# A change to a kernel

A Trainium2 kernel in raw Bass. Each change is traced through the code before it is run; then its result is given, and at the end why.

## The inputs

From the reference program:

~~~python
kernel_name = 'mk_decoder_postln_d1_seqx_r8_6158b8'
~~~

The reference program's inputs, by name, type and shape:

~~~text
x: float32 [32, 64, 128]
ctx_1024: float32 [32, 64, 128]
L0_attn_in_proj_w: float32 [384, 128]
L0_attn_in_proj_b: float32 [384]
L0_attn_out_proj_w: float32 [128, 128]
L0_attn_out_proj_b: float32 [128]
L0_xattn_Wq: float32 [128, 128]
L0_xattn_bq: float32 [128]
L0_xattn_Wk: float32 [128, 128]
L0_xattn_bk: float32 [128]
L0_xattn_Wv: float32 [128, 128]
L0_xattn_bv: float32 [128]
L0_xattn_Wo: float32 [128, 128]
L0_xattn_bo: float32 [128]
L0_ffn_sW1: float32 [1, 128, 512]
L0_ffn_sb1: float32 [1, 512]
L0_ffn_sW2: float32 [1, 512, 128]
L0_ffn_sb2: float32 [1, 128]
L0_ffn_rW1: float32 [15, 128, 256]
L0_ffn_rb1: float32 [15, 256]
L0_ffn_rW2: float32 [15, 256, 128]
L0_ffn_rb2: float32 [15, 128]
L0_ffn_gW: float32 [128, 15]
L0_ffn_gb: float32 [15]
~~~

## The kernel

This version passes the check below. Parts that the changes do not touch are left out, as marked.

~~~python
from contextlib import ExitStack
import concourse.bass as bass
from concourse import mybir
F32 = mybir.dt.float32
I32 = mybir.dt.int32
BF16 = mybir.dt.bfloat16
ALU = mybir.AluOpType
ACT = mybir.ActivationFunctionType
AX_X = mybir.AxisListType.X
P = 128
E = 128
S, B = 32, 64
T = S * B
NG = T // P
NC = 4
# ... lines 16 to 21 left out
C_ID = 0
# ... lines 23 to 44 left out
NB = 8
# ... lines 46 to 53 left out
def build(nc, x_t, x_n, ctx_k, ctx_v, w_pack, c_pack, b_row, e_w, e_b2, g_w, g_b, k_row, dst_rows, out):
# ... lines 55 to 58 left out
    with ExitStack() as ctx:
# ... lines 60 to 63 left out
        psum = ctx.enter_context(nc.psum_tensor("psum", [P, 8 * 512], F32))
        bank = [psum[:, 512 * i:512 * i + 512] for i in range(8)]
# ... lines 66 to 73 left out
        x_rows = sb("x_rows", [P, NG, E])
# ... lines 75 to 85 left out
        x1_pre = sb("x1_pre", [P, 2, 4, E])
        bn1 = sb("bn1", [P, 2, 4, 6])
        mean_var1 = sb("mean_var1", [P, 2, 4, 2])
# ... lines 89 to 127 left out
        x1 = x_rows
# ... lines 129 to 133 left out
        x2_pre = x1_pre
# ... lines 135 to 157 left out
        acc = x_rows
# ... lines 159 to 177 left out
        ident = consts[:, C_ID:C_ID + P]
# ... lines 179 to 195 left out
        s_x_biased = sem("s_x_biased")
# ... lines 197 to 199 left out
        s_v_rows = sem("s_v_rows")
# ... lines 201 to 215 left out
        s_attn_proj = sem("s_attn_proj")
        s_ln1 = sem("s_ln1")
        s_rstd1 = sem("s_rstd1")
        s_x1 = sem("s_x1")
        s_x1_stored = [sem(f"s_x1_stored{c}") for c in range(2)]
# ... lines 221 to 264 left out
        s_ln3 = sem("s_ln3")
        s_rstd3 = sem("s_rstd3")
        s_rstd3_early = sem("s_rstd3_early")
        s_final = sem("s_final")
        s_final_v = sem("s_final_v")
        s_out = sem("s_out")
        s_ctx = [[sem(f"s_ctx{a}{h}") for h in range(2)] for a in range(2)]
        s_ctx_proj = sem("s_ctx_proj")
        s_ctx_row = sem("s_ctx_row")
        s_ctx_turned = sem("s_ctx_turned")
        s_k_heads2 = sem("s_k_heads2")
        s_v_pairs = sem("s_v_pairs")
        s_x1_loaded = [sem(f"s_x1_loaded{c}") for c in range(NC)]
        s_x1_turned = sem("s_x1_turned")
        s_x1T = sem("s_x1T")
        s_cq_proj = sem("s_cq_proj")
        s_q_row = sem("s_q_row")
        s_q_turned = sem("s_q_turned")
        s_q_heads2 = sem("s_q_heads2")
        s_q_first = sem("s_q_first")
        s_q_first_v = sem("s_q_first_v")
        s_scores2 = sem("s_scores2")
        s_maxes2 = sem("s_maxes2")
        s_shifted2 = sem("s_shifted2")
        s_exps2 = sem("s_exps2")
        s_inv_sums2 = sem("s_inv_sums2")
        s_probs2 = sem("s_probs2")
        s_probs2_v = sem("s_probs2_v")
        s_out_psum = sem("s_out_psum")
        s_out_cols = sem("s_out_cols")
        s_out_rows = sem("s_out_rows")
        s_o_turned = sem("s_o_turned")
        s_o_rowsT = sem("s_o_rowsT")
        s_cross_proj = sem("s_cross_proj")
        s_x1_biased = sem("s_x1_biased")
        s_ln2 = sem("s_ln2")
        s_rstd2 = sem("s_rstd2")
        s_nmean2 = sem("s_nmean2")
        s_x2 = sem("s_x2")
        block = ctx.enter_context(nc.Block(no_gpsimd_drain=True))
        SP = mybir.EngineType.SP
        SCALE1 = float(D) ** -0.5
        SCALE2 = float(E) ** -0.5
        CTX_EARLY = 5
        LAST_BANK = (7, 1, 2, 3)
        NORM_V = 14
        CHAIN_BANK = (5, 4, 5, 4)
        RELOAD_LAG = 9
        RELOAD_LAST = 57
        SUMS_AT = (39, 48, 57)
        ROOTS_AFTER = 53
        SHARED_TILES = (8, 14, 20, 26)
        SHARED_BANK = (6, 6, 5, 4)
        def reload_y(queue, c):
            for k in range(TOPK):
                queue.dma_start(routed_y[k][:, 4 * c:4 * c + 4, :],
                                y_tok[NT * P:NT * P + TOPK * T, :].rearrange("(k p g) e -> k p g e", g=NG, p=P)[k][:, 4 * c:4 * c + 4, :]
                                ).then_inc(s_y_loaded[c] if c < NC - 1 else s_y_last[k], 16)
        def ln3_steps(c):
            return 2 * min(c, NC - 2) + 3 * max(c - (NC - 2), 0)
        def tile_of(m, what):
            return t_data[m // 32 * 32 + what:m // 32 * 32 + what + 1, m % 32:m % 32 + 4]
        def tile_weights(t):
            return stage[:, t % NS, :]
        def shared_bank(k, a):
            return bank[2 * (k % 2) + a]
        def store(queue, c, i):
            dst = out.rearrange("(j c n) (h b) e -> c (n h) b j e", j=PAIRS, c=NC, h=2)[c, i, :, :, :]
            queue.dma_start(dst, acc[:, 4 * c + i, :]).then_inc(s_out, 16)
        @block.sync
        def _(sp):
            sp.dma_start(weights[:, 0:2 * E], w_pack[:, 0:2 * E]).then_inc(s_w_qk, 16)
            sp.dma_start(xT[:, 0:512], x_t[:, 0:512]).then_inc(s_xT[0], 16)
            sp.dma_start(weights[:, 2 * E:4 * E], w_pack[:, 2 * E:4 * E]).then_inc(s_w_vo, 16)
            for c in range(1, NC):
                sp.dma_start(xT[:, 512 * c:512 * c + 512], x_t[:, 512 * c:512 * c + 512]).then_inc(s_xT[c], 16)
            sp.dma_start(weights[:, 4 * E:8 * E], w_pack[:, 4 * E:8 * E]).then_inc(s_w_cross, 16)
            def ctx_loaded(a, h):
                dst, src = ((ctxT_k, ctx_k), (ctxT_v, ctx_v))[h]
                sp.dma_start(dst[:, 2 * a:2 * a + 2, :, :], src[:, 2 * a:2 * a + 2, :, :]).then_inc(s_ctx[a][h], 16)
            ctx_loaded(0, 0)
            sp.dma_start(bias_rows[:, :], b_row.partition_broadcast(P)).then_inc(s_bias_rows, 16)
            def v_stored(c):
                sp.wait_ge(s_v_rows, c + 1)
                sp.dma_start(v_scr.rearrange("(g p) e -> p g e", p=P)[:, 4 * c:4 * c + 4, :],
                             v_rows[:, 4 * c:4 * c + 4, :]).then_inc(s_v_stored[c], 16)
            def v_by_batch(c):
                sp.wait_ge(s_v_stored[c], 16)
                for g in range(4):
# ... lines 354 to 360 left out
            sp.dma_start(x_rows[:, :, :], x_n).then_inc(s_x_rows, 16)
# ... lines 362 to 373 left out
            for c in range(NC):
                sp.wait_ge(s_x1, 4 * c + 4)
                sp.dma_start(x1_scr.rearrange("(g p) e -> p g e", p=P)[:, 4 * c:4 * c + 4, :],
                             x1_pre[:, c % 2, :, :]).then_inc(s_x1_stored[c % 2], 16)
            for c in range(2):
                sp.wait_ge(s_x1_stored[c], 16 * NC // 2)
# ... lines 380 to 449 left out
        def _(pe):
# ... lines 451 to 454 left out
            def proj_v(c):
# ... lines 456 to 458 left out
                if c >= 2:
                    pe.wait_ge(s_v_rows, c - 1)
# ... lines 461 to 476 left out
            def proj_k(c):
                pe.wait_ge(s_xT[c], 16)
                if c >= 1:
                    pe.wait_ge(s_k_heads, c)
                first = P if c == 0 else 0
                pe.matmul(bank[1][:, first:512], weights[:, W_K:W_K + E], xT[:, 512 * c + first:512 * c + 512],
                          start=True, stop=True).then_inc(s_k_proj, 1)
            def proj_start():
                pe.wait_ge(s_xT[0], 16)
                pe.matmul(bank[4][:, 0:P], weights[:, W_Q:W_Q + E], xT[:, 0:P], start=True, stop=True).then_inc(s_first_proj, 1)
                pe.matmul(bank[5][:, 0:P], weights[:, W_K:W_K + E], xT[:, 0:P], start=True, stop=True).then_inc(s_first_proj, 1)
            def scores(g):
                c, j = g // 4, g % 4
                if g == 0:
                    pe.wait_ge(s_prep, 2)
                if g == 0:
                    pe.wait_ge(s_q_start, 1)
                    pe.wait_ge(s_k_start, 1)
                else:
                    pe.wait_ge(s_q_heads, c + 1)
                    pe.wait_ge(s_k_heads, c + 1)
                if g >= 2:
                    pe.wait_ge(s_exps, g - 1)
                for b in range(4):
                    o = 128 * j + 32 * b
                    mm = pe.matmul(bank[2 + g % 2][:, 128 * b:128 * b + 128], q_heads[:, c % 2, 4 * j + b, :],
                                   k_heads[:, c % 2, :, o:o + 32], start=(b == 0), stop=False, skip_group_check=True)
                mm.then_inc(s_scores, 1)
            def subtract_max(g):
                pe.wait_ge(s_maxes, g + 1)
                pe.matmul(bank[2 + g % 2][:, :], neg_id[:, :], maxes[:, g % 2, :].unsqueeze(2).broadcast_to([P, 16, 32]),
                          start=False, stop=True, skip_group_check=True).then_inc(s_shifted, 1)
            def weighted(g):
                pe.wait_ge(s_probs_turned, g + 1)
                pe.wait_ge(s_v_blocks[g // 4], 64)
                if g >= 2:
                    pe.wait_ge(s_head_out, g - 1)
                for b in range(4):
                    for h in range(4):
                        o = 128 * b + 32 * h
                        mm = pe.matmul(bank[4 + g % 2][32 * h:32 * h + 32, 32 * b:32 * b + 32],
# ... lines 518 to 532 stand in the diff
                    pe.wait_ge(s_w_cross, 16)
                if i in (0, 1, 4, 5):
                    pe.wait_ge(s_ctx[o // 2][h], 16)
                bk = bank[0]
                if i < CTX_EARLY - 1:
                    bank0_free()
                    bank0_reader[0] = (s_ctx_row, i + 1)
                else:
                    bk = bank[5]
                    if i == CTX_EARLY - 1:
                        pe.wait_ge(s_head_out, NG)
                    else:
                        pe.wait_ge(s_ctx_row, i)
                src = (ctxT_k, ctxT_v)[h]
                w = (X_K, X_V)[h]
                for j in range(4):
                    mm = pe.matmul(bk[:, E * j:E * j + E], src[:, o, j, :], weights[:, w:w + E], start=True, stop=True)
                mm.then_inc(s_ctx_proj, 1)
            def x1_turned(c):
                if c == NC - 1:
                    pe.wait_ge(s_k_heads, NC)
                    pe.wait_ge(s_exps, NG)
                for j in range(4):
                    pe.wait_ge(s_x1, 4 * c + j + 1)
                    bk = bank[LAST_BANK[j] if c == NC - 1 else 6 + c % 2]
                    mm = pe.transpose(bk[:, P * j:P * j + P], x1_pre[:, c % 2, j, :], ident)
                    if j == 3 or c == NC - 1:
                        mm.then_inc(s_x1_turned, 1)
            def proj_cq(o):
                if o == 0:
                    pe.wait_ge(s_q_heads, NC)
                    pe.wait_ge(s_k_heads, NC)
                    pe.wait_ge(s_ctx_row, CTX_EARLY - 1)
                    pe.wait_ge(s_exps, NG)
                    pe.wait_ge(s_head_out, NG)
                    pe.wait_ge(s_x1T, NC)
                if o >= 1:
                    pe.wait_ge(s_q_row, o)
                for j in range(4):
                    mm = pe.matmul(bank[4][:, E * j:E * j + E], x1T_room[:, 512 * o + P * j:512 * o + P * j + P],
                                   weights[:, X_Q:X_Q + E], start=True, stop=True)
                mm.then_inc(s_cq_proj, 1)
            def scores2(p):
                o, m = p // PAIRS, 2 * (p % PAIRS)
                if o == 0:
                    pe.wait_ge(s_q_first, 1 if p == 0 else 2)
                    pe.wait_ge(s_q_first_v, 1 if p == 0 else 2)
                else:
                    pe.wait_ge(s_q_heads2, o)
                pe.wait_ge(s_k_heads2, o + 1)
                if p >= 2:
                    pe.wait_ge(s_exps2, p - 1)
                for r in range(2):
                    for a in range(2):
                        for n in range(2):
                            cols = slice(64 * (m + n), 64 * (m + n) + 64)
                            mm = pe.matmul(bank[2 * (p % 2) + a][64 * n:64 * n + 64, 256 * r:256 * r + 256],
                                           k_heads2[64 * a:64 * a + 64, r, o, cols], q_heads2[64 * a:64 * a + 64, o % 2, cols, :],
                                           start=(r == 0), stop=False, skip_group_check=True)
                mm.then_inc(s_scores2, 1)
            def subtract_max2(p):
                pe.wait_ge(s_maxes2, p + 1)
                for k in range(2):
                    mm = pe.matmul(bank[2 * (p % 2) + k], neg_id[:, :], maxes2[:, p % 2, :].unsqueeze(1).unsqueeze(3).broadcast_to([P, 2, B, 4]),
                                   start=False, stop=True, skip_group_check=True)
                mm.then_inc(s_shifted2, 1)
            def weighted2(p):
# ... lines 600 to 614 left out
            chain_reader = {4: (s_q_row, OCT), 5: (s_ctx_row, 2 * OCT)}
# ... lines 616 to 621 left out
            def orow_turned(c):
                pe.wait_ge(s_out_rows, c + 1)
                bk = chain_bank(c, (s_o_rowsT, c + 1))
                for h in range(2):
                    for n in range(2):
                        j = 2 * n + h
                        r = 512 * h + 256 * n + P * h
                        mm = pe.transpose(bk[:, P * j:P * j + P], out_rows[:, c % 2, r:r + P], ident)
# ... lines 630 to 636 left out
            def x2_turned(c):
                pe.wait_ge(s_x2, 4 * c + 4)
                bk = chain_bank(c, (s_x2T, c + 1))
                for j in range(4):
                    mm = pe.transpose(bk[:, P * j:P * j + P], x2[:, 4 * c + j, :], ident)
# ... lines 642 to 660 left out
            def gates_turned(h):
# ... lines 662 to 664 left out
                pe.transpose(bank[7][:, P * h:P * h + P], gates[:, 8 * h:8 * h + 8, :].rearrange("p g e -> p (g e)"),
                             ident).then_inc(s_gates_turned, 1)
# ... lines 667 to 677 left out
            def shared_out(c, j):
                if j == 0:
# ... lines 680 to 684 left out
                        pe.wait_ge(s_acc, 1)
                    if c == 2:
                        pe.wait_ge(s_selected, NC - 1)
                    if c == NC - 1:
                        pe.wait_ge(s_ends, 2)
                    pe.matmul(bank[SHARED_BANK[c]][:, :], gatesT[:, c // 2, :], b2_blocks[:, c % 2, :], start=True, stop=False,
                              skip_group_check=True)
                o = bank[SHARED_BANK[c]][:, E * j:E * j + E]
                for k in range(2 * c, 2 * c + 2):
                    for a in range(2):
                        mm = pe.matmul(o, h_shared[c % 2][:, k % 2, a, P * j:P * j + P],
                                       expert_w[:, NE + k % 2, FE + E * a:FE + E * a + E], start=False,
                                       stop=(k % 2 == 1 and a == 1), skip_group_check=True)
                if j == 3:
                    mm.then_inc(s_shared_out, 1)
            proj_start()
            proj_q(0)
            proj_k(0)
            scores(0)
            proj_v(0)
            scores(1)
            subtract_max(0)
            proj_q(1)
            subtract_max(1)
            proj_k(1)
            scores(2)
            proj_v(1)
            subtract_max(2)
            scores(3)
            proj_ctx(0)
            subtract_max(3)
            proj_v(2)
            scores(4)
            proj_ctx(1)
            weighted(0)
            proj_v(3)
            subtract_max(4)
            proj_q(2)
            scores(5)
            scores(6)
            weighted(1)
# ... lines 726 to 731 stand in the diff
            subtract_max(6)
            subtract_max(7)
            out_proj(1)
            proj_ctx(3)
            weighted(3)
            scores(8)
            out_proj(2)
            proj_q(3)
            out_proj(3)
            weighted(4)
            subtract_max(8)
            scores(9)
            scores(10)
            weighted(5)
# ... lines 746 to 751 stand in the diff
            weighted(7)
            subtract_max(11)
            out_proj(5)
            scores(12)
            out_proj(6)
            out_proj(7)
            scores(13)
            subtract_max(12)
            weighted(8)
            subtract_max(13)
            weighted(9)
            scores(14)
            x1_turned(0)
# ... lines 765 to 770 stand in the diff
            subtract_max(15)
            x1_turned(1)
            weighted(12)
            out_proj(10)
# ... lines 775 to 780 stand in the diff
            out_proj(14)
            out_proj(15)
            proj_ctx(4)
            x1_turned(2)
            x1_turned(3)
            proj_ctx(5)
            proj_cq(0)
            proj_ctx(6)
            proj_cq(1)
            scores2(0)
            scores2(1)
            subtract_max2(0)
            proj_cq(2)
            subtract_max2(1)
            scores2(2)
            scores2(3)
            proj_cq(3)
            subtract_max2(2)
            weighted2(0)
            proj_ctx(7)
            subtract_max2(3)
            scores2(4)
            scores2(5)
            weighted2(1)
            weighted2(2)
            subtract_max2(4)
            subtract_max2(5)
            weighted2(3)
            scores2(6)
            orow_turned(0)
            scores2(7)
            out_proj2(0)
            subtract_max2(6)
            weighted2(4)
            weighted2(5)
            scores2(8)
            subtract_max2(7)
            scores2(9)
            x2_turned(0)
            subtract_max2(8)
            logits(0)
# ... lines 822 to 882 left out
            def tile_turned(t):
# ... lines 884 to 886 left out
                pe.transpose(bank[t % 2][:, 0:P], x_tile[:, t % NB, 0:E], ident).then_inc(s_tile_turned, 1)
# ... lines 888 to 920 left out
        def _(act):
# ... lines 922 to 952 left out
            def u_out(g):
                act.wait_ge(s_head_psum, g + 1)
                if g >= 2:
                    act.wait_ge(s_attn_proj, g - 1)
# ... lines 957 to 959 left out
            act.mul(neg_id[:, :], ident, -1.0).then_inc(s_prep, 1)
            act.wait_ge(s_prep, 2)
            def v_out(c):
                act.wait_ge(s_v_proj, c + 1)
                act.copy(v_rows[:, 4 * c:4 * c + 4, :].rearrange("p g e -> p (g e)"), bank[6 + c % 2][:, :]).then_inc(s_v_rows, 1)
            def x1T_by_octet(c):
                if c == NC - 1:
                    for j in range(4):
                        act.wait_ge(s_x1_turned, c + j + 1)
                        a = act.copy(x1T_out[:, c, :, j, :, :],
                                     bank[LAST_BANK[j]][:, P * j:P * j + P].rearrange("p (t o n) -> p n t o", t=16, o=OCT))
                    a.then_inc(s_x1T, 1)
                    return
                act.wait_ge(s_x1_turned, c + 1)
# ... lines 974 to 976 left out
                a.then_inc(s_x1T, 1)
# ... lines 978 to 1185 left out
            for i in range(NT + 1):
                if i < NT:
# ... lines 1188 to 1191 left out
                    for a in range(2):
                        ins = act.activation(h_tile[:, t % 2, a, :], bank[2 + t % 2][:, P * a:P * a + P], ACT.Gelu,
                                             bias=tile_weights(t)[:, EW - 2 + a:EW - 1 + a])
                    ins.then_inc(s_h_tile, 1)
# ... lines 1196 to 1215 left out
        def _(dve):
# ... lines 1217 to 1230 left out
            def k_masked_first():
                dve.wait_ge(s_prep, 2)
                dve.wait_ge(s_first_proj, 2)
                for h in range(4):
                    ins = dve.tensor_scalar(k_heads[:, 0, h, 0:P], bank[5][:, 0:P], m_h4[:, h:h + 1], bias_k_masked[:, h:h + 1],
                                            ALU.mult, ALU.add)
                ins.then_inc(s_k_start, 1)
                dve.wait_ge(s_k_proj, 1)
                for h in range(4):
                    ins = dve.tensor_scalar(k_heads[:, 0, h, P:512], bank[1][:, P:512], m_h4[:, h:h + 1],
                                            bias_k_masked[:, h:h + 1], ALU.mult, ALU.add)
                ins.then_inc(s_k_heads, 1)
            def ctx_out(i):
                o, h = i // 2, i % 2
                if i == 0:
                    dve.wait_ge(s_bias_rows, 16)
                dve.wait_ge(s_ctx_proj, i + 1)
                if i >= 2:
                    dve.wait_ge(s_ctx_turned, i - 1)
                bk = bank[0] if i < CTX_EARLY - 1 else bank[5]
                if h == 0:
                    dve.tensor_tensor(ctx_row[:, 0, :].rearrange("p (j h d) -> p j h d", j=16, h=4),
                                      bk.rearrange("p (h j d) -> p j h d", h=4, j=16),
                                      bias_rows[:, R_XK:R_XK + E].rearrange("p (j d) -> p j d", d=D).unsqueeze(2)
                                      .broadcast_to([P, 16, 4, D]), ALU.add).then_inc(s_ctx_row, 1)
                else:
                    dve.tensor_tensor(ctx_row[:, 1, :].rearrange("p (k d j) -> p k d j", k=2, d=D),
                                      bk.rearrange("p (k j d) -> p k d j", k=2, d=D),
                                      bias_rows[:, R_XV:R_XV + 2 * E].rearrange("p (j d) -> p d j", d=D).unsqueeze(1)
                                      .broadcast_to([P, 2, D, 32]), ALU.add).then_inc(s_ctx_row, 1)
            def ctx_turned(i):
                o, h = i // 2, i % 2
                dve.wait_ge(s_ctx_row, i + 1)
                if o >= 2:
                    if h == 0:
                        dve.wait_ge(s_k_heads2, o - 1)
                    else:
                        dve.wait_ge(s_v_pairs, o - 1)
                dve.transpose((kT, v_turned)[h][:, o % 2, :], ctx_row[:, h, :]).then_inc(s_ctx_turned, 1)
            def row_max(g):
                dve.wait_ge(s_scores, g + 1)
                if g >= 2:
                    dve.wait_ge(s_shifted, g - 1)
                with nc.allow_low_precision(reason="any shift near the maximum serves the softmax"):
                    dve.tensor_reduce(maxes[:, g % 2, :], bank[2 + g % 2][:, :].rearrange("p (a t) -> p a t", t=S),
                                      AX_X, ALU.max).then_inc(s_maxes, 1)
            def row_sum(g):
                dve.wait_ge(s_exps, g + 1)
                dve.tensor_reduce(prob_sums[:, g % 2, :], probs[:, g % 3, :].rearrange("p (a t) -> p a t", t=S),
                                  AX_X, ALU.add).then_inc(s_inv_sums, 1)
                dve.wait_ge(s_inv_sums, 2 * (g + 1) - 1)
                if g >= 2:
                    dve.wait_ge(s_probs, g - 1)
                dve.reciprocal(inv_sums[:, g % 2, :], prob_sums[:, g % 2, :]).then_inc(s_inv_sums, 1)
            def turn(g):
                dve.wait_ge(s_probs, g + 1)
# ... lines 1287 to 1314 stand in the diff
                if o >= 1:
                    dve.wait_ge(s_q_turned, o)
                dve.tensor_tensor(q_row.rearrange("p (j h d) -> p j h d", j=16, h=4),
                                  bank[4].rearrange("p (h j d) -> p j h d", h=4, j=16),
                                  bias_rows[:, R_XQ:R_XQ + E].rearrange("p (j d) -> p j d", d=D).unsqueeze(2)
                                  .broadcast_to([P, 16, 4, D]), ALU.add).then_inc(s_q_row, 1)
            def q_turned(o):
                dve.wait_ge(s_q_row, o + 1)
                if o == 2:
                    dve.wait_ge(s_q_first, 2)
                    dve.wait_ge(s_q_first_v, 2)
                if o == 3:
                    dve.wait_ge(s_q_heads2, 1)
                dve.transpose(qT[:, o % 2, :], q_row).then_inc(s_q_turned, 1)
            def q_masked_first(ms):
                dve.wait_ge(s_q_turned, 1)
                for h in range(2, 4):
                    ins = dve.tensor_scalar(q_heads2[:, 0, 64 * ms.start:64 * ms.stop, h].rearrange("p (m t) -> p m t", t=B),
                                            qT[:, 0, :].rearrange("p (t m) -> p m t", m=8)[:, ms, :], m_h4[:, h:h + 1],
                                            None, ALU.mult)
                ins.then_inc(s_q_first_v, 1)
            def o_turned(o):
                dve.wait_ge(s_out_cols, PAIRS * (o + 1))
                if o >= 2:
                    dve.wait_ge(s_o_turned, o - 1)
                for h in range(2):
                    half = slice(512 * h, 512 * h + 512)
                    ins = dve.transpose(out_rows[:, o % 2, half].rearrange("p (n j d) -> p j n d", n=4, j=16),
                                        out_cols[:, o % 2, half].rearrange("p (j n d) -> p j n d", n=4, j=16))
                ins.then_inc(s_out_rows, 1)
            def head_max(p):
                dve.wait_ge(s_scores2, p + 1)
                if p >= 2:
                    dve.wait_ge(s_shifted2, p - 1)
                with nc.allow_low_precision(reason="any shift near the maximum serves the softmax"):
                    dve.tensor_reduce(maxes2[:, p % 2, :],
                                      psum[:, 1024 * (p % 2):1024 * (p % 2) + 1024].rearrange("p (g t x) -> p t g x", g=4, x=4),
                                      mybir.AxisListType.XY, ALU.max).then_inc(s_maxes2, 1)
            def head_sum(p):
                dve.wait_ge(s_exps2, p + 1)
                dve.tensor_reduce(prob_sums2[:, p % 2, :], probs2[:, p % 3, :].rearrange("p (t h) -> p t h", t=B),
                                  AX_X, ALU.add).then_inc(s_inv_sums2, 1)
# ... lines 1357 to 1367 left out
            def ln2_stats(c):
# ... lines 1369 to 1372 left out
                dve.tensor_tensor(x2_pre[:, c % 2, :, :].rearrange("p g e -> p (g e)"), bank[CHAIN_BANK[c]],
                                  x1[:, 4 * c:4 * c + 4, :].rearrange("p g e -> p (g e)"), ALU.add).then_inc(s_ln2, 1)
                dve.wait_ge(s_ln2, 4 * c + 1)
                for j in range(4):
                    ins = dve.bn_stats(bn2[:, c % 2, j, :], x2_pre[:, c % 2, j, :])
                ins.then_inc(s_ln2, 1)
                dve.wait_ge(s_ln2, 4 * c + 2)
                for j in range(4):
                    ins = dve.bn_aggr(mean_var2[:, c % 2, j, 0:2], bn2[:, c % 2, j, :])
                ins.then_inc(s_ln2, 1)
                dve.wait_ge(s_ln2, 4 * c + 3)
                dve.tensor_reduce(rstd2[:, c % 2, :], mean_var2[:, c % 2, :, 1:3], AX_X, ALU.add).then_inc(s_ln2, 1)
# ... lines 1385 to 1389 left out
            def routed(ins):
                step[0] += 1
                ins.then_inc(s_routed, 1)
                dve.wait_ge(s_routed, step[0])
            def route_top(c):
# ... lines 1395 to 1398 left out
                dve.tensor_tensor(route_in[:, :, 0:NE], bank[CHAIN_BANK[c]][:, 0:64].rearrange("p (g e) -> p g e", e=16)[:, :, 0:NE],
                                  router_b[:, :].unsqueeze(1).broadcast_to([P, 4, NE]), ALU.add).then_inc(s_logits_shifted, 1)
                dve.wait_ge(s_logits_shifted, 2 * c + 1)
                for g in range(4):
                    ins = dve.max(route_in[:, g, NE:NE + 8], route_in[:, g, 0:NE])
                routed(ins)
                for g in range(4):
                    ins = dve.max_index(top_experts[:, g, :], route_in[:, g, NE:NE + 8], route_in[:, g, 0:NE])
                routed(ins)
# ... lines 1408 to 1410 left out
                with nc.allow_low_precision(reason="zeros and ones"):
                    routed(dve.tensor_reduce(chosen[:, 4 * c:4 * c + 4, :], o4.rearrange("p g k e -> p g e k"), AX_X, ALU.add))
                with nc.allow_low_precision(reason="small whole numbers"):
                    routed(dve.tensor_reduce(chosen_sum[:, :], chosen[:, 4 * c:4 * c + 4, :].rearrange("p g e -> p e g"), AX_X, ALU.add))
                    dve.tensor_tensor(carry[:, c + 1, :], carry[:, c, :], chosen_sum[:, :], ALU.add).then_inc(s_chosen, 1)
                dve.tensor_tensor(route_exp[:, :, :], route_in[:, :, 0:NE + TOPK],
                                  route_in[:, :, NE:NE + 1].broadcast_to([P, 4, NE + TOPK]), ALU.subtract).then_inc(s_logits_shifted, 1)
            def route_slots(c):
# ... lines 1419 to 1423 left out
                with nc.allow_low_precision(reason="whole numbers below 2**24"):
                    dve.tensor_reduce(slot[:, 12 * c:12 * c + 12], selected[:, :, :], AX_X, ALU.add).then_inc(s_slots, 1)
            def route_gates(c):
# ... lines 1427 to 1429 left out
                routed(dve.tensor_reduce(lsc, route_exp[:, :, 0:NE], AX_X, ALU.add))
# ... lines 1431 to 1439 left out
                dve.tensor_copy(run_data[:, 1, :], row_consts[:, K_RUN:K_END])
                dve.tensor_scalar(carry[:, 0, :], row_consts[:, K_BASE:K_BASE + NE], 1.0 / P, None, ALU.mult).then_inc(s_router_ready, 1)
                dve.wait_ge(s_head_psum, NG)
                dve.tensor_copy(payloads[:, :, :, E + 1].bitcast(I32),
                                result_rows[:, 0:NG * TOPK].rearrange("p (g k) -> p g k", k=TOPK)).then_inc(s_router_ready, 1)
                dve.wait_ge(s_router_ready, 5)
            def shared_result(c):
                dve.wait_ge(s_shared_out, c + 1)
                dve.scalar_tensor_tensor(out=acc[:, 4 * c:4 * c + 4, :],
                                         in0=x2[:, 4 * c:4 * c + 4, :], scalar=2.0,
                                         in1=bank[SHARED_BANK[c]].rearrange("p (g e) -> p g e", e=E),
                                         op0=ALU.mult, op1=ALU.add).then_inc(s_acc, 1)
            k_masked_first()
            row_max(0)
            row_max(1)
            row_sum(0)
            row_sum(1)
            turn(0)
            row_max(2)
            turn(1)
            row_max(3)
            row_sum(2)
            ctx_out(0)
            ctx_turned(0)
            row_sum(3)
            ctx_out(1)
            turn(2)
            row_max(4)
            row_max(5)
            row_sum(4)
            ctx_turned(1)
            turn(3)
            row_max(6)
            turn(4)
            row_sum(5)
            row_max(7)
            ctx_out(2)
            ctx_turned(2)
            row_sum(6)
            ctx_out(3)
            row_sum(7)
# ... lines 1481 to 1487 stand in the diff
            row_sum(8)
            row_max(10)
            turn(7)
            ln1_apply(0)
            row_sum(9)
            turn(8)
            row_max(11)
            turn(9)
# ... lines 1496 to 1502 stand in the diff
            row_sum(12)
            turn(11)
            ln1_apply(1)
            row_max(14)
            row_sum(13)
            row_max(15)
            turn(12)
            row_sum(14)
# ... lines 1511 to 1520 stand in the diff
            ln1_apply(3)
            router_ready()
            ctx_turned(4)
            ctx_out(5)
            q_out(0)
            q_turned(0)
            ctx_turned(5)
            q_masked_first(slice(0, 2))
            q_out(1)
            q_masked_first(slice(2, 8))
            ctx_out(6)
            head_max(0)
            head_max(1)
            q_turned(1)
            ctx_turned(6)
            head_sum(0)
            q_out(2)
            head_max(2)
            head_sum(1)
            head_max(3)
            q_turned(2)
            head_sum(2)
            head_sum(3)
            head_max(4)
            head_max(5)
            ctx_out(7)
            q_out(3)
            head_sum(4)
            o_turned(0)
            head_sum(5)
            head_max(6)
            head_max(7)
            ln2_stats(0)
            head_sum(6)
            ln2_mean(0)
            ctx_turned(7)
            head_max(8)
            head_sum(7)
            head_max(9)
            q_turned(3)
# ... lines 1561 to 1611 left out
            routed(dve.tensor_reduce(flat, by_level, AX_X, ALU.add))
            routed(dve.tensor_scalar(flat, flat, 1.0, None, ALU.add))
            for c in range(NL):
                ins = dve.tensor_tensor(by_expert[:, c, :, :], totals[:, c, :].unsqueeze(1).broadcast_to([P, NE, NE]),
                                        row_consts[:, K_L:K_FIRST].rearrange("p (e j) -> p e j", j=NE), ALU.mult)
            routed(ins)
            routed(dve.tensor_reduce(more_sum[:, 1:NL + 1, :], by_expert, AX_X, ALU.add))
# ... lines 1619 to 1621 left out
            dve.tensor_scalar(t_late[:, :], used_f[:, 0:NB], 16.0, None, ALU.add).then_inc(s_late, 1)
            routed(dve.tensor_tensor(run_end[:, :, :], run_end[:, :, :],
                                     more_sum[:, 0:NL, NE - 1:NE].broadcast_to([P, NL, NE]), ALU.add))
            dve.tensor_scalar(run_over[:, 1:RUNS + 1], run_end[:, :, :].rearrange("p c e -> p (c e)"), place, None, ALU.is_le)
            routed(dve.tensor_tensor(totals[:, :, :], totals[:, :, :], run_end[:, :, :], ALU.subtract))
            routed(dve.scalar_tensor_tensor(out=run_data[:, 0, 0:RUNS].rearrange("p (c e) -> p c e", c=NL), in0=totals[:, :, :],
                                            scalar=float(P), in1=row_consts[:, K_BASE:K_BASE + NE].unsqueeze(1)
                                            .broadcast_to([P, NL, NE]), op0=ALU.mult, op1=ALU.add))
# ... lines 1630 to 1632 left out
            routed(dve.tensor_reduce(tile_data[:, 0:2], run_data[:, :, :], AX_X, ALU.add))
            routed(dve.scalar_tensor_tensor(out=tile_data[:, 0:1], in0=place, scalar=float(P), in1=tile_data[:, 0:1],
                                            op0=ALU.mult, op1=ALU.add))
# ... lines 1636 to 1661 left out
            def tiles_landed():
                routed(dve.tensor_copy(done_count[:, :], more_sum[0:1, NL - 1:NL + 1, NE - 1]))
                for n in range(2):
                    routed(dve.tensor_scalar(used_f[:, :], row_consts[0:1, K_T:K_T + TABLE], done_count[:, n:n + 1], 16.0,
                                             ALU.is_lt, ALU.mult))
                    with nc.allow_low_precision(reason="whole numbers below 2**24"):
                        ins = dve.tensor_reduce(t_landed[0:1, n, :], used_f[:, :].rearrange("p (j k) -> p k j", k=NB), AX_X, ALU.add)
                    if n == 0:
                        routed(ins)
                ins.then_inc(s_landed, 1)
            def added(c, k):
# ... lines 1673 to 1680 left out
                dve.tensor_tensor(acc[:, 4 * c:4 * c + 4, :], acc[:, 4 * c:4 * c + 4, :],
                                  routed_y[k][:, 4 * c:4 * c + 4, :], ALU.add).then_inc(s_y_sum, 1)
            def sum_stats(c):
                dve.wait_ge(s_y_sum, 4 * c + TOPK)
                for j in range(4):
                    ins = dve.bn_stats(bn3[:, 4 * c + j, :], acc[:, 4 * c + j, :])
                ins.then_inc(s_y_sum, 1)
                dve.wait_ge(s_y_sum, 4 * c + TOPK + 1)
                for j in range(4):
                    ins = dve.bn_aggr(mean_var3[:, 4 * c + j, :], bn3[:, 4 * c + j, :])
                ins.then_inc(s_ln3, 1)
                dve.wait_ge(s_ln3, ln3_steps(c) + 1)
                dve.tensor_scalar(var_eps3[:, 4 * c:4 * c + 4], mean_var3[:, 4 * c:4 * c + 4, 1], EPS, None, ALU.add).then_inc(s_ln3, 1)
# ... lines 1694 to 1696 left out
            def sum_mean(c0, c1, root):
# ... lines 1698 to 1702 left out
                routed(dve.scalar_tensor_tensor(out=rstd3[:, gs], in0=newton3[:, gs], scalar=1.5, in1=rstd3[:, gs],
                                                op0=ALU.add, op1=ALU.mult))
                dve.scalar_tensor_tensor(out=nmean3[:, gs], in0=mean_var3[:, gs, 0], scalar=-1.0,
                                         in1=rstd3[:, gs], op0=ALU.mult, op1=ALU.mult).then_inc(s_nmean3, 1)
            def sum_applied(first, count, root):
                dve.wait_ge(s_nmean3, root)
                for g in range(first, first + count):
                    dve.tensor_scalar(acc[:, g, :], acc[:, g, :], rstd3[:, g:g + 1], nmean3[:, g:g + 1],
                                      ALU.mult, ALU.add).then_inc(s_final_v, 1)
# ... lines 1712 to 1715 left out
            for t in range(NT):
                xinT_out(t)
                if t == 3:
                    shared_result(2)
                if t == SHARED_TILES[-1] + 2:
                    shared_result(NC - 1)
                if t % 4 == 1:
                    tile_rows(t - 1)
                for c in range(NC - 1):
                    if t - SUMS_AT[c] in (0, 1, 2):
                        added(c, t - SUMS_AT[c])
                    if t == SUMS_AT[c] + 3:
                        sum_stats(c)
                if NS <= t + 2 < NT:
                    expert_of = expert_staged(t + 2, expert_of)
            dve.wait_ge(s_rstd3_early, NC - 2)
            gs = slice(0, 4 * (NC - 2))
            dve.scalar_tensor_tensor(out=nmean3[:, gs], in0=mean_var3[:, gs, 0], scalar=-1.0, in1=rstd3[:, gs],
                                     op0=ALU.mult, op1=ALU.mult).then_inc(s_nmean3, 1)
            sum_applied(0, 4 * (NC - 2), 1)
            added(NC - 1, 0)
            added(NC - 1, 1)
            sum_mean(NC - 2, NC - 1, 1)
            added(NC - 1, 2)
            sum_stats(NC - 1)
            sum_mean(NC - 1, NC, 2)
            sum_applied(4 * (NC - 1), 2, 3)
        @block.gpsimd
        def _(pool):
            pool.memset(v_blocks[:, B // 4:B, :].rearrange("p b e -> p (b e)"), 0.0).then_inc(s_v_zero, 1)
            pool.memset(minus_half[:, :], -0.5)
            def x_biased(c):
                if c == 0:
                    pool.wait_ge(s_x_rows, 16)
                    pool.wait_ge(s_bias_rows, 16)
                pool.tensor_tensor(x_rows[:, 4 * c:4 * c + 4, :], x_rows[:, 4 * c:4 * c + 4, :],
                                   bias_rows[:, R_BO:R_BO + E].unsqueeze(1).broadcast_to([P, 4, E]), ALU.add).then_inc(s_x_biased, 1)
            def normalise(g):
                pool.wait_ge(s_inv_sums, 2 * (g + 1))
                pool.tensor_tensor(probs[:, g % 3, :].rearrange("p (a t) -> p a t", t=S),
# ... lines 1756 to 1762 stand in the diff
            def normalise2(p):
                pool.wait_ge(s_inv_sums2, 2 * (p + 1))
                pool.tensor_tensor(probs2[:, p % 3, :].rearrange("p (t h) -> p t h", t=B),
                                   probs2[:, p % 3, :].rearrange("p (t h) -> p t h", t=B),
                                   inv_sums2[:, p % 2, :].unsqueeze(2).broadcast_to([P, B, 16]), ALU.mult).then_inc(s_probs2, 1)
            def x1_biased(c):
                pool.wait_ge(s_x1_loaded[c], 32)
                pool.tensor_tensor(x1[:, 4 * c:4 * c + 4, :], x1[:, 4 * c:4 * c + 4, :],
                                   bias_rows[:, R_XO:R_XO + E].unsqueeze(1).broadcast_to([P, 4, E]), ALU.add).then_inc(s_x1_biased, 1)
            def rsqrt2(c):
                pool.wait_ge(s_ln2, 4 * (c + 1))
                pool.tensor_tensor(rstd2[:, c % 2, :], rstd2[:, c % 2, :], minus_half[:, :], ALU.pow).then_inc(s_rstd2, 1)
            def scatter(first, count):
                for n in range(first, first + count):
                    g, k = n // TOPK, n % TOPK
                    if n % 12 == 0:
                        pool.wait_ge(s_slots, g // 4 + 1)
                        pool.wait_ge(s_payload_gates, g // 4 + 1)
                        pool.wait_ge(s_payloads, 2 * (g // 4) + 2)
                    if n == SOON:
                        pool.wait_ge(s_late_rows, 16)
                    pool.indirect_dma_start(out=x_srt, out_offset=bass.IndirectOffsetOnAxis(
                        ap=slot[:, n:n + 1], axis=0), in_=payloads[:, g, k, :], in_offset=None).then_inc(s_scattered if 1 <= n < SOON else s_late_rows, 16)
            normalise(0)
            normalise(1)
            normalise(2)
            normalise(3)
            x_biased(0)
            normalise(4)
            normalise(5)
            x_biased(1)
            normalise(6)
            x_biased(2)
            normalise(7)
            x_biased(3)
            rsqrt1(0)
            normalise(8)
            normalise(9)
            normalise(10)
            normalise(11)
# ... lines 1803 to 1911 left out
~~~

## The check

Each version is built for the chip and then run in the instruction-level simulator with its race detector on. The run must end, and the outputs must be finite and agree with the reference within bounds. A version can fail by a data race, a semaphore race, a deadlock, NaN or inf, wrong values, a read of memory that it has not written, or a refusal by the build. The simulator fills memory that was never written with NaN and refuses most reads of bytes that still belong to an earlier tile.

## Change 1, to the kernel above

~~~diff
--- before.py
+++ after.py
@@ -518,15 +518,19 @@
                                        v_blocks[:, 4 * g + b, h:E:4], probs_turned[:, g % 2, o:o + 32],
                                        start=True, stop=True)
                 mm.then_inc(s_head_psum, 1)
+            def x_laid(c):
+                if c == 0:
+                    pe.wait_ge(s_v_rows, NC)
+                if c >= 2:
+                    pe.wait_ge(s_x1T, c - 1)
+                pe.wait_ge(s_x_biased, c + 1)
+                pe.matmul(bank[6 + c % 2][:, :], ident, x_rows[:, 4 * c:4 * c + 4, :].rearrange("p g e -> p (g e)"),
+                          start=True, stop=False, skip_group_check=True)
             def out_proj(g):
                 c, j = g // 4, g % 4
                 pe.wait_ge(s_head_out, g + 1)
-                if g == 0:
-                    pe.wait_ge(s_v_rows, NC)
-                if j == 0 and c >= 2:
-                    pe.wait_ge(s_x1T, c - 1)
                 pe.matmul(bank[6 + c % 2][:, E * j:E * j + E], head_out[:, g % 2, :], weights[:, W_O:W_O + E],
-                          start=True, stop=True).then_inc(s_attn_proj, 1)
+                          start=False, stop=True, skip_group_check=True).then_inc(s_attn_proj, 1)
             def proj_ctx(i):
                 o, h = i // 2, i % 2
                 if i == 0:
@@ -726,6 +730,7 @@
             subtract_max(5)
             proj_k(2)
             weighted(2)
+            x_laid(0)
             out_proj(0)
             scores(7)
             proj_ctx(2)
@@ -746,6 +751,7 @@
             subtract_max(9)
             proj_k(3)
             subtract_max(10)
+            x_laid(1)
             out_proj(4)
             weighted(6)
             scores(11)
@@ -765,6 +771,7 @@
             weighted(10)
             scores(15)
             subtract_max(14)
+            x_laid(2)
             out_proj(8)
             out_proj(9)
             weighted(11)
@@ -775,6 +782,7 @@
             out_proj(11)
             weighted(13)
             weighted(14)
+            x_laid(3)
             out_proj(12)
             out_proj(13)
             weighted(15)
@@ -1287,28 +1295,24 @@
                 if g >= 2:
                     dve.wait_ge(s_head_psum, g - 1)
                 dve.transpose(probs_turned[:, g % 2, :], probs[:, g % 3, :]).then_inc(s_probs_turned, 1)
-            def ln1_added(c):
+            def ln1_stats(c):
                 dve.wait_ge(s_attn_proj, 4 * c + 4)
-                dve.wait_ge(s_x_biased, c + 1)
                 if c >= 2:
                     dve.wait_ge(s_x1, 4 * (c - 1))
-                    dve.wait_ge(s_x1_stored[c % 2], 16 * (c // 2))
-                    dve.wait_ge(s_x1_turned, c - 1)
-                dve.tensor_tensor(x1_pre[:, c % 2, :, :].rearrange("p g e -> p (g e)"), bank[6 + c % 2][:, :],
-                                  x_rows[:, 4 * c:4 * c + 4, :].rearrange("p g e -> p (g e)"), ALU.add).then_inc(s_ln1, 1)
-            def ln1_stats(c):
-                dve.wait_ge(s_ln1, 3 * (c + 1) - 2)
                 for j in range(4):
-                    ins = dve.bn_stats(bn1[:, c % 2, j, :], x1_pre[:, c % 2, j, :])
+                    ins = dve.bn_stats(bn1[:, c % 2, j, :], bank[6 + c % 2][:, E * j:E * j + E])
                 ins.then_inc(s_ln1, 1)
-                dve.wait_ge(s_ln1, 3 * (c + 1) - 1)
+                dve.wait_ge(s_ln1, 2 * (c + 1) - 1)
                 for j in range(4):
                     ins = dve.bn_aggr(mean_var1[:, c % 2, j, :], bn1[:, c % 2, j, :])
                 ins.then_inc(s_ln1, 1)
             def ln1_apply(c):
                 dve.wait_ge(s_rstd1, 2 * (c + 1))
+                if c >= 2:
+                    dve.wait_ge(s_x1_stored[c % 2], 16 * (c // 2))
+                    dve.wait_ge(s_x1_turned, c - 1)
                 for j in range(4):
-                    dve.tensor_scalar(x1_pre[:, c % 2, j, :], x1_pre[:, c % 2, j, :], mean_var1[:, c % 2, j, 0:1],
+                    dve.tensor_scalar(x1_pre[:, c % 2, j, :], bank[6 + c % 2][:, E * j:E * j + E], mean_var1[:, c % 2, j, 0:1],
                                       rstd1[:, c % 2, j:j + 1], ALU.subtract, ALU.mult).then_inc(s_x1, 1)
             def q_out(o):
                 dve.wait_ge(s_cq_proj, o + 1)
@@ -1481,7 +1485,6 @@
             row_max(8)
             turn(5)
             ctx_turned(3)
-            ln1_added(0)
             turn(6)
             ln1_stats(0)
             row_max(9)
@@ -1496,7 +1499,6 @@
             row_sum(10)
             row_sum(11)
             row_max(12)
-            ln1_added(1)
             row_max(13)
             ln1_stats(1)
             turn(10)
@@ -1511,10 +1513,8 @@
             turn(13)
             row_sum(15)
             turn(14)
-            ln1_added(2)
             turn(15)
             ln1_stats(2)
-            ln1_added(3)
             ln1_stats(3)
             ln1_apply(2)
             ctx_out(4)
@@ -1756,7 +1756,7 @@
                                    probs[:, g % 3, :].rearrange("p (a t) -> p a t", t=S),
                                    inv_sums[:, g % 2, :].unsqueeze(2).broadcast_to([P, 16, S]), ALU.mult).then_inc(s_probs, 1)
             def rsqrt1(c):
-                pool.wait_ge(s_ln1, 3 * (c + 1))
+                pool.wait_ge(s_ln1, 2 * (c + 1))
                 pool.tensor_scalar(rstd1[:, c % 2, :], mean_var1[:, c % 2, :, 1], EPS, None, ALU.add).then_inc(s_rstd1, 1)
                 pool.wait_ge(s_rstd1, 2 * (c + 1) - 1)
                 pool.tensor_tensor(rstd1[:, c % 2, :], rstd1[:, c % 2, :], minus_half[:, :], ALU.pow).then_inc(s_rstd1, 1)
~~~

### Trace

1. The diff, hunk by hunk.
- A new PE routine `x_laid(c)` runs an identity matmul of `x_rows[:, 4c:4c+4, :]` into all 512 columns of `bank[6 + c % 2]`, `start=True, stop=False`. It takes over the waits on `s_v_rows` and `s_x1T` and adds `s_x_biased`.
- `out_proj(g)` loses those two waits and writes with `start=False`.
- Four calls of `x_laid` are added, before `out_proj(0)`, `(4)`, `(8)` and `(12)`.
- `ln1_added` goes. `ln1_stats` reads the bank. `ln1_apply` reads the bank, writes `x1_pre`, and takes the `s_x1_stored` and `s_x1_turned` waits.
- The three hunks of DVE calls drop the `ln1_added` calls.
- `rsqrt1` waits for 2 per `c` on `s_ln1` where it waited for 3.

2. Does the accumulation hold? For c=0, `x_laid(0)` with `start=True` clears bank 6's bits and sets all 512 columns. `out_proj(0..3)` then add at columns 0, 128, 256 and 384 with `start=False`. The Trainium skill's PSUM page says a matmul without the first flag adds where the bit is set. No other group starts in bank 6 between `x_laid(0)` and `out_proj(3)` in the printed PE order: `scores` use banks 2 and 3, `weighted` banks 4 and 5, early `proj_ctx` bank 0, `proj_k` bank 1. `proj_q` is left out here. The sum is x + projection, as before.

3. Operands. `ident` serves `pe.transpose` of `x1_pre`, and `x_rows` and `x1_pre` are both made by `sb` with no dtype shown. The moving operand is 512 columns wide and the output 2 KiB, one bank. `bn_stats` and `tensor_scalar` read PSUM on DVE, with one tensor input each, which is legal. The `mean_var1` and `rstd1` scalars do not count as a second input.

4. Semaphore counts. `s_ln1` now rises by 2 per c: stats at 1, 3, 5, 7, aggr at 2, 4, 6, 8. The inner wait is `2 * (c + 1) - 1` = 1, 3, 5, 7, and `rsqrt1` waits for 2, 4, 6, 8. These agree. `s_x1` still rises by 4 per c.

5. Could the new wait on `s_x_biased` lock up? `x_laid(0)` needs `x_biased(0)`, which follows `normalise(3)` and so `row_sum(3)`. On DVE `row_sum(3)` stands before `turn(2)`, which the preceding `weighted(2)` needs anyway. `x_laid(1)` needs `normalise(5)`, whose `subtract_max(5)` was issued earlier on PE. For c=2 and c=3 the needs are `normalise(6)` and `normalise(7)`, earlier still. `x_laid(2)` waits for `s_x1T` >= 1 after `x1_turned(0)`, and `x_laid(3)` for 2 after `x1_turned(1)`. No cycle is visible.

6. Removed waits of `ln1_added`. `s_x1_stored` and `s_x1_turned` protect `x1_pre[:, c % 2]`; the first write of it is now in `ln1_apply`, where both stand. `s_x_biased` moved to PE. The alias `x1 = x_rows` is reloaded after both `s_x1_stored` waits; those imply `s_x1` = 16, hence all `out_proj`, and matmuls complete in program order, so the PE read of `x_rows` is over.

7. What now holds banks 6 and 7 longer? Formerly DVE's last touch of the bank was `ln1_added`, complete before any `s_x1`. Now `ln1_apply` reads `bank[6 + c % 2][:, E * j:E * j + E]` for j = 0..3, each incrementing `s_x1`. The next writer is `x1_turned(c)`: for each j, `pe.wait_ge(s_x1, 4 * c + j + 1)`, then `pe.transpose(bk[:, P * j:P * j + P], ...)`, with `bk` the same bank 6 + c%2 for c < 3. The question is whether PE can write columns 0:128 while DVE still reads 128:256.

8. c=0: `x1_turned(0)` follows `scores(14)`, which waits for `s_exps` >= 13. That needs the shift of g=12, so `s_maxes` >= 13, so `row_max(12)` on DVE, which stands after `ln1_apply(0)`. A retired `row_max(12)` puts all four reads behind. c=1: `x1_turned(1)` follows `subtract_max(15)`, which waits for `s_maxes` >= 16; `row_max(15)` follows `ln1_apply(1)`. Both are closed by other waits.

9. c=2: PE's order is `out_proj(14)`, `out_proj(15)`, `proj_ctx(4)`, `x1_turned(2)`. DVE's is `ln1_stats(2)`, `ln1_stats(3)`, `ln1_apply(2)`, `ctx_out(4)`. `proj_ctx(4)` waits for `s_head_out` >= NG, which does not involve `ln1_apply(2)`. So PE is parked at `s_x1` >= 9. When j=0 finishes, `s_x1` becomes 9 and PE writes `bank[6][:, 0:128]`, while DVE goes straight on to read `bank[6][:, 128:256]`. Nothing orders the transpose of j=0 after the reads of j=1, 2, 3. The bytes are disjoint, but the bank and all four quadrants are the same. The PSUM page states that a TensorE write against a VectorE read in one bank and quadrant raises a collision even at disjoint columns.

10. c=3: `LAST_BANK[0]` is 7, and `ln1_apply(3)` reads bank 7. `x1_turned(3)` j=0 waits only for `s_x1` >= 13 and writes `bank[7][:, 0:128]` while DVE reads bank 7 from column 128. The same conflict arises; j=1..3 go to banks 1, 2, 3. The extra waits there, `s_k_heads` and `s_exps`, say nothing of `ln1_apply(3)`.

11. Could an unseen line close c=2? `x1_turned` is printed in full, with only the per-j wait. Its predecessor `proj_ctx(4)` also has `s_w_cross` or `s_ctx` waits, which come from loads. `ctx_out(4)` comes after `ln1_apply(2)` on DVE, but PE waits on `s_ctx_row` only from i=5, after both `x1_turned` calls.

12. Weighing: accumulation, counts, buffer reuse and progress hold. The unordered PE write and DVE read of bank 6, then of bank 7, remain, on the normal schedule and not only on a rare one. The forecast is a PSUM bank conflict at `x1_turned(2)` against `ln1_apply(2)`. The doubt is whether the detector judges by bank or only by bytes; by bytes alone this version would pass.

Verdict before the run: it fails with a data race (chance of passing: 22 in 100).

### Result

The version failed with a data race.

~~~text
PsumBankConflict: PSUM bank conflict (core 0): PE WRITE(psum) and the earlier DVE READ(psum) both use PSUM bank 6, partitions 0-31, and nothing orders them: the earlier instruction is DVE instruction #137 and engine PE is only synchronized with DVE instructions through #134.
Prior Instruction I-4288 : DVE TensorScalarPtr out=[dt.float32@x1_pre_set+384:[[1024, 128], [1, 128]]] in=[dt.float32@psum_set+3456:[[4096, 128], [1, 128]], dt.float32@mean_var1_set+6:[[16, 128], [1, 1]], dt.float32@rstd1_set+3:[[8, 128], [1, 1]]] op0=AluOpType.subtract reverse0=False op1=AluOpType.mult reverse1=False apply_transpose=False is_tensor_scalar_addr=False is_scalar_tensor_tensor=False is_tensor_tensor_scan=False negate_second_output=False  update:S[s_x1]++1
Current Instruction I-1690 :  PE Matmult wait:S[s_x1]>=9 out=[dt.float32@psum_set+3072:[[4096, 128], [1, 128]]] in=[dt.float32@consts_set:[[272, 128], [1, 128]], dt.float32@x1_pre_set:[[1024, 128], [1, 128]]] start_tensor_calc=True stop_tensor_calc=True is_transpose=True tile_size=(128, 128) tile_position=(0, 0) 
~~~

## Trying a fix

Step 9 found it: DVE #137 is `ln1_apply(2)`, j=3, reading `psum_set+3456` (bank 6, column 384), while the PE transpose at 3072 waits only for `s_x1` >= 9, which covers #134, j=0. Step 10 names the same slip in bank 7. The first write needs all four reads.

~~~diff
--- before.py
+++ after.py
@@ -557,6 +557,6 @@
                     pe.wait_ge(s_k_heads, NC)
                     pe.wait_ge(s_exps, NG)
+                pe.wait_ge(s_x1, 4 * c + 4)
                 for j in range(4):
-                    pe.wait_ge(s_x1, 4 * c + j + 1)
                     bk = bank[LAST_BANK[j] if c == NC - 1 else 6 + c % 2]
                     mm = pe.transpose(bk[:, P * j:P * j + P], x1_pre[:, c % 2, j, :], ident)
~~~

Each `x1_turned(c)` now starts after all four bank reads of `ln1_apply(c)`: counts 12 and 16 close banks 6 and 7. No cycle appears, since `ln1_apply(2)` and `ln1_apply(3)` need only earlier `x1_turned` calls, and `ctx_out(4)` needs `proj_ctx(4)`, issued before. Increment counts stay unchanged. The remaining risk is a second bank conflict or a tolerance miss hidden behind the first fault, perhaps involving left-out lines; it looks small. Chance of passing: 88 in 100.

The patched version passed the check.

The run confirms that this wait clears the check; no chip run was made. It cures both banks, though bank 7's part was not tested alone. At c=2 and c=3 the overlap of the octet's first transposes with its later applies is given up; at c=0 and c=1 other waits already excluded it, as step 8 shows. At c=3 another bank in `LAST_BANK[0]`, with its own waits, could keep it. "need only earlier `x1_turned` calls" is too narrow: `ln1_apply` also waits on `s_rstd1` and `s_x1_stored`.

## Why change 1 failed

The rule, in the message and the Trainium skill's PSUM page, goes by bank and quadrant. The page measures errors and wrong data for a TensorE write overlapping a VectorE read even at disjoint columns, so a run on the chip could raise that error or read wrong data; no chip run of this kernel is shown.

Before the change `ln1_added(c)` was DVE's last reader of the octet's bank, finished before that octet's first `s_x1` increment.

The trace in hindsight. Steps 9 and 10 hold, and step 9 decided the case. Step 12's doubt is settled: the check goes by bank and partitions, not bytes. Step 10's bank 7 fault was not reported, since the run stopped earlier; in the patched version the wait for `s_x1` >= 16 closes it.

Step 7's "complete before any `s_x1`" is too wide: `ln1_added(1)` stood after `ln1_apply(0)`, so `s_x1` was already due to reach 4. It held only for the same octet.

Step 8's closing of c=0 and c=1 fits the first report being at c=2. For c=0 its path through `s_exps`, whose Activation code is left out, is not needed: `subtract_max(13)` stands before `x1_turned(0)` on PE and itself waits for `s_maxes` >= 14.

Step 11's claim that PE waits on `s_ctx_row` "only from i=5" is too wide: `bank0_reader[0] = (s_ctx_row, i + 1)` points to earlier waits, likely through `bank0_free()`, whose body is left out. Those reach at most `ctx_out(3)`, which stands before `ln1_apply(2)` on DVE, so the step's conclusion holds.

To carry over. When a loop's last stage is changed to read PSUM directly and signals per slice, check whether a per-slice wait lets another engine access the same bank and quadrant while later slices are still being read.
